# A change to a kernel

A Trainium2 kernel in raw Bass. Each change is traced through the code before it is run; then its result is given, and at the end why.

## The inputs

From the reference program:

~~~python
kernel_name = 'mk_decoder_postln_d1_seqx_r8_d3d1ed'
~~~

The reference program's inputs, by name, type and shape:

~~~text
x: float32 [64, 64, 256]
ctx_2048: float32 [64, 64, 256]
L0_attn_qkv_w: float32 [768, 256]
L0_attn_qkv_b: float32 [768]
L0_attn_out_w: float32 [256, 256]
L0_attn_out_b: float32 [256]
L0_attn_alibi_slopes: float32 [16]
L0_xattn_Wh: float32 [2, 128, 128]
L0_xattn_wg_w: float32 [256, 256]
L0_xattn_wo_w: float32 [256, 256]
L0_xattn_gn_gamma: float32 [256]
L0_xattn_gn_beta: float32 [256]
L0_ffn_gate_w: float32 [64, 256]
L0_ffn_experts_w1: float32 [64, 176, 256]
L0_ffn_experts_w2: float32 [64, 256, 176]
L0_ffn_shared_gate_up: float32 [704, 256]
L0_ffn_shared_down: float32 [256, 352]
~~~

## The kernel

This version passes the check below. Parts that the changes do not touch are left out, as marked.

~~~python
from contextlib import ExitStack
import math
import numpy as np
import concourse.bass as bass
from concourse import mybir
F32 = mybir.dt.float32
BF16 = mybir.dt.bfloat16
I32 = mybir.dt.int32
U32 = mybir.dt.uint32
ACT = mybir.ActivationFunctionType
ALU = mybir.AluOpType
AX = mybir.AxisListType.X
P = 128
B, S, D = 64, 64, 256
T = B * S
NT = T // P
H, HD = 16, 16
VD = HD + 1
RH = 2
E, I, K = 64, 176, 6
# ... lines 21 to 23 left out
SE = (0, P, SH - P)
BLOCKS = T * K // P + E
# ... lines 26 to 33 stand in the diff
ORD = NT + 1
ORDER = [8 * m + 2 * g + par for g in range(4) for m in range(2) for par in range(2)]
LN_EPS, GN_EPS = 1e-5, 1e-3
PAGE = ("need", "start", "filled", "beyond", "taken", "base", "place", "moved", "top")
# ... lines 38 to 41 left out
UW = 2 * (IM + IQ) + 2 * D
QUAD_CREDIT = {"ux_evac": 4, "silu_done": 5, "y_evac": 6}
# ... lines 44 to 50 stand in the diff
        sems = {}
        def sem(name):
            if name not in sems:
                sems[name] = ctx.enter_context(nc.semaphore(name))
            return sems[name]
        def ev(name, t):
            n = PER_TILE.get(name, 1)
            return sem(name), (t + 1 + CREDIT) * n
# ... lines 59 to 67 left out
        def tiles(eng, lags, ways=2):
            deep = -(-max(l for l, _ in lags) // ways) * ways
            for s in range(deep):
                for l, f in lags:
                    if s - l >= 0:
                        f((s - l) // ways, (s - l) % ways)
            with eng.Fori(0, (NT - deep) // ways) as i:
                for r in range(ways):
                    for l, f in lags:
                        f(i + (deep + r - l) // ways, (r - l) % ways)
            for s in range(NT, NT + deep):
                for l, f in lags:
                    if 0 <= s - l < NT:
                        f((s - l) // ways, (s - l) % ways)
        def expert_of(group, v):
            return (group & (E - 1)) + ((group >> (4 + 2 * v)) & 3) if v else group & (E - 1)
        def quad(name, q):
            return sem(name), q + 1 + QUAD_CREDIT[name]
        def quads(eng, lags, looked_up=(), table=None, per=1, top=1 << 12):
            deep = 4
            looped = eng.value_load(looped_n[0:1, 0:1], min_val=T * K // P // 8 - deep // 2, max_val=BLOCKS // 8 - deep // 2)
            def words_of(q):
                return [eng.value_load(table[0:1, bass.ds(q * per + v, 1)], min_val=0, max_val=top - 1) for v in range(per)]
            def run(k_of, wanted, words=None, then=None):
                for s in range(2):
                    word = words[s] if words else None
                    for n, (l, f) in enumerate(lags):
                        if wanted(s - l):
                            k, u = k_of(s - l), (s - l) % 2
                            if f in looked_up:
                                if word is None:
                                    word = words_of(2 * k + u)
                                f(k, u, *word)
                            else:
                                f(k, u)
                        if n == 0 and then is not None:
                            then(s)
            for g in range(deep // 2):
                run(lambda x: (x + 2 * g) // 2, lambda x: x + 2 * g >= 0)
            if looked_up:
                first_q = deep - max(l for l, f in lags if f in looked_up)
                ahead = []
                for n in range(2 * per):
                    reg = eng.alloc_register()
                    ahead.append(reg)
                    eng.reg_load(reg, table[0:1, first_q * per + n:first_q * per + n + 1])
            with eng.Fori(0, looped) as i:
                if looked_up:
                    words = [[eng.snap(ahead[r * per + v], min_val=0, max_val=top - 1) for v in range(per)] for r in range(2)]
                    def load_ahead(s):
                        for n in range(s * per, (s + 1) * per):
                            eng.reg_load(ahead[n], table[0:1, bass.ds(i * (2 * per) + (first_q + 2) * per + n, 1)])
                    run(lambda x: i + (deep + x) // 2, lambda x: True, words, load_ahead)
                else:
# ... lines 122 to 127 stand in the diff
            return consts[name][0]
        first_consts = ("ident", "wht", "wqkv", "bqk", "bv", "kpar", "rel", "causal", "slopes", "wout", "bout",
                        "tri_f")
        kc = "(c p) n -> p c n"
        ident = const("ident", a["ident"], [P, P])
# ... lines 133 to 147 left out
        beta = const("beta", a["beta"], [P, 2])
        wgate = const("wgate", a["gate_t"].rearrange(kc, p=P), [P, 2, E])
        pair = const("pair", a["pair"], [P, P])
        tri_f = const("tri_f", a["tri"], [P, P])
# ... lines 152 to 158 stand in the diff
        ones = sb("ones", [P, P], BF16)
        bqs = sb("bqs", [P, 2])
        m2 = sb("m2", [P, RH, P])
        eps = sb("eps", [P, 2])
# ... lines 163 to 169 stand in the diff
        def part(shape):
            n = math.prod(shape)
# ... lines 172 to 175 left out
        xtall = part([NT, 2, P])
# ... lines 177 to 183 left out
        bias = part([H, S])
# ... lines 185 to 214 left out
        chosen = [sb(f"chosen{u}", [P, E], BF16) for u in range(2)]
        topm = [sb(f"topm{u}", [P, 8]) for u in range(2)]
# ... lines 217 to 224 stand in the diff
        pages = [sb(f"pages{u}", [P, E]) for u in range(2)]
        taken_pages = part([NT, E])
# ... lines 227 to 229 left out
        row = [sb(f"row{u}", [P, ROW]) for u in range(4)]
# ... lines 231 to 243 left out
        packed = sb("packed", [1, BW // 4], I32)
# ... lines 245 to 259 left out
        ur = carve(8, ROW)
        uxt = carve(16, P)
        x_used[0] = NT * 2 * P
        uw = carve(8, UW)
# ... lines 264 to 274 stand in the diff
        ps_q, ps_k = ([psum[:, 0, (2 * m + i) * P:(2 * m + i + 1) * P] for m in range(2)] for i in range(2))
# ... lines 276 to 290 left out
        ps_uy = psum[:, 4:8, 0:D]
        block = ctx.enter_context(nc.Block())
        def rows(t):
            return bass.ds(t * P, P)
        def slot(buf, t):
            names = "bcd"[:len(buf.shape) - 2]
            spaced = " ".join(names)
            return buf[:, bass.ds(t, 1)].rearrange(f"p a {spaced} -> p (a {names[0]}) {' '.join(names[1:])}")
        def load(eng, dst, src, name):
            eng.dma_start(dst, src).then_inc(sem(name), 16)
        def ld(name, k, u, n=1):
            return sem(f"{name}{u}"), 16 * n * (k + 1)
# ... lines 303 to 308 left out
                eng.dma_start(junk[0:1, n:n + 1], a["ident"][0:1, n:n + 1]).then_inc(sem(name), 16)
        def two(stage):
            return lambda k, u: stage(2 * k + u // 2, u % 2)
        primed = [0]
        n_first, n_late = 16 * len(first_consts), 16 * (len(consts) - len(first_consts) + 2)
        def settle(eng):
            eng.sem_inc(sem("waits_passed"), 1)
        @block.sync
        def _(sp):
            for name in first_consts:
                sp.dma_start(consts[name][0][:], consts[name][1]).then_inc(sem("first_consts"), 16)
# ... lines 320 to 322 left out
            sp.wait_ge(sem("zeroed"), 5)
            def load_a(k, u):
                t = 2 * k + u
                sp.wait_ge(*ev("xnb_done", t - 2))
                load(sp, xn[u][:], a["x"][rows(2 * k + u), :], f"xn_ld{u}")
            def fill(k, u):
                for i in range(2):
                    sp.dma_start(listd[bass.ds((2 * (2 * k + u) + i) * FILL * P, FILL * P), :]
                                 .rearrange("(h p) n -> p h n", p=P), zeros[:]).then_inc(sem("filled"), 16)
            tiles(sp, [(0, load_a), (0, fill)])
            def load_b(k, u):
                t = 4 * k + u
                sp.wait_ge(*ev("a_added", t - 4))
                load(sp, cbt[u][:], a["ctx_t"][:, bass.ds(t * P, P)].rearrange("(c p) n -> p c n", p=P), f"cbt_ld{u}")
            tiles(sp, [(0, load_b)], ways=4)
            def load_c(k, u):
# ... lines 339 to 345 stand in the diff
                  .then_inc(sem("w_ld"), 16)
            for i in range(WS):
                if i:
                    sp.wait_ge(sem("w_ld"), 16 * i)
                load_weights(i, i)
            sp.wait_ge(sem("tables"), 1)
            with sp.Fori(1, E // WS) as k:
                for i in range(WS):
                    e = WS * k + i
                    done = sp.value_load(first[0:1, bass.ds(e - WS + 1, 1)], min_val=0, max_val=BLOCKS)
                    sp.wait_ge(sem("w_ld"), 16 * e)
                    settle(sp)
                    sp.wait_ge(sem("w_copied"), done + 4 * CREDIT)
# ... lines 359 to 372 stand in the diff
            credit(pe, "qk_ready", "v_ready", "s_ready", "pt_ready", "o_ready", "ot_ready", "r_ready",
                   "xbt_ready", "mxt_ready", "a_added", "zw_ready", "co_ready", "ct_ready",
                   "cr_ready", "x2t_ready", "lg_ready", "gu_ready", "rank_ready", "sd_ready",
                   "ux_ready", "h_ready", "y_ready")
# ... lines 377 to 381 left out
            def project_v(k, u):
                t = 2 * k + u
                pe.wait_ge(*ld("xt_ld", k, u))
# ... lines 385 to 590 left out
                m.then_inc(sem("y_ready"), 1)
            def b_up(k, u):
                q = 2 * k + u
                pe.wait_ge(*quad("ux_evac", q))
                pe.wait_ge(*quad("silu_done", q - 1))
                pe.wait_ge(*ev("w_copied", q))
# ... lines 597 to 609 left out
            def b_x_t(k, u):
                q = 2 * k + u
                pe.wait_ge(sem(f"ur_ld{u}"), 64 * (k + 1))
                pe.wait_ge(*quad("ux_evac", q - 1))
                for v in range(4):
                    for c in range(2):
                        m = pe.transpose(ps_ux[:, v // 2, (2 * (v % 2) + c) * P:(2 * (v % 2) + c + 1) * P],
                                         ur[:, 4 * u + v, c * P:(c + 1) * P], ident[:])
                m.then_inc(sem("ux_ready"), 1)
            quads(pe, [(3, b_down), (2, b_up), (1, b_x_t)])
        @block.scalar
# ... lines 621 to 627 stand in the diff
            act.wait_ge(sem("bqs_done"), 1)
            act.wait_ge(sem("vbd_zeroed"), 6)
            act.wait_ge(sem("m2_ready"), 1)
            act.activation(m2[:], ps_ot, ACT.Copy).then_inc(sem("m2_done"), 1)
# ... lines 632 to 645 left out
            def norm_apply(name, t, u, src, dst=None):
                act.wait_ge(*ev(name + "_rstd", t))
                _, _, _, _, rs, y = ln[name, u]
                act.activation(y[:] if dst is None else dst, src, ACT.Identity, bias=shift[name, u][1][:],
                               scale=rs[:]).then_inc(sem(name + "_done"), 1)
# ... lines 651 to 690 left out
            def xbt_evac(k, u):
                t = 2 * k + u
                act.wait_ge(*ev("xbt_ready", t))
                act.activation(slot(xtall, t), ps_bt, ACT.Copy).then_inc(sem("xbt_evac"), 1)
            tiles(act, [(0, xbt_evac)])
            def z_evac(k, u):
# ... lines 697 to 699 left out
                act.activation(zt[u][:], ps_z, ACT.Copy).then_inc(sem("z_evac"), 1)
            def w_evac(k, u):
# ... lines 702 to 704 left out
                act.activation(wt[u][:], ps_w, ACT.Relu).then_inc(sem("w_evac"), 1)
            def group_apply(k, u):
# ... lines 707 to 709 left out
                act.activation(ln["gn", u][5][:], ps_co, ACT.Identity, bias=pair_sh[u][:, 0:1],
                               scale=pair_rs[u][:, 0:1]).then_inc(sem("gn_done"), 1)
            def apply2(k, u):
# ... lines 713 to 719 stand in the diff
                               scale=pair_rs[own][:, 1:2]).then_inc(sem("ln2_done"), 1)
            def scale_shift(k, u):
# ... lines 722 to 724 left out
                for c in range(2):
                    q = act.activation(yt[u][:, c, :], ps_ct[:, c, :], ACT.Identity, bias=beta[:, c:c + 1],
                                       scale=gamma[:, c:c + 1])
                q.then_inc(sem("yt_done"), 1)
            def x2t_evac(k, u):
# ... lines 730 to 732 left out
                act.activation(x2t[u][:], ps_x2t, ACT.Copy).then_inc(sem("x2t_evac"), 1)
            def lg_evac(k, u):
# ... lines 735 to 737 left out
                act.activation(lg[u][:, 0:E], ps_lg, ACT.Copy).then_inc(sem("lg_evac"), 1)
            def top6_negative(k, u):
                t = 2 * k + u
                act.wait_ge(*ev("top_done", t))
                act.wait_ge(*ev("wexp_done", t - 2))
                act.activation(ntop[u][:], top[u][:, 0:1], ACT.Copy, scale=-1.0).then_inc(sem("ntop_done"), 1)
# ... lines 744 to 751 stand in the diff
                act.activation(row[u][:, D:D + K], topi[u % 2][:, 0:K], ACT.Copy).then_inc(sem("tope_done"), 1)
            def th_g(k, u):
                t = 2 * k + u
                act.wait_ge(*ev("gu_ready", t))
# ... lines 756 to 762 stand in the diff
            act.wait_ge(*ev("scattered", NT - 1))
# ... lines 764 to 780 stand in the diff
                act.wait_ge(*half("h_ready", q, 0))
# ... lines 782 to 789 left out
            def store_e(k, u):
                t = 4 * k + u
                act.wait_ge(*ev("ln3_done", t))
                act.dma_start(out[rows(t), :], ln["ln3", u][5][:]).then_inc(sem(f"out_st{u}"), 16)
            tiles(act, [(0, apply3), (0, store_e)], ways=4)
            for u in range(4):
                act.wait_ge(sem(f"out_st{u}"), 16 * (NT // 4 + 1))
        @block.gpsimd
        def _(pool):
            pool.memset(eps[:, 0:1], LN_EPS).then_inc(sem("pool_const"), 1)
# ... lines 800 to 807 stand in the diff
            pool.wait_ge(sem("first_consts"), n_first)
            def rstd(name, col, ways=2):
                def stage(k, u):
                    t = ways * k + u
                    _, _, mv, ve, rs, _ = ln[name, u]
                    pool.wait_ge(*ev(name + "_mv", t))
                    pool.tensor_tensor(ve[:], mv[:, 1:2], eps[:, col:col + 1], ALU.add).then_inc(sem(name + "_var"), 1)
                    pool.wait_ge(*ev(name + "_var", t))
                    pool.wait_ge(*ev(name + "_done", t - ways))
                    pool.tensor_tensor(rs[:], ve[:], mhalf[:], ALU.pow)
                    nm, sh_ = shift[name, u]
                    pool.tensor_tensor(nm[:], mv[:, 0:1], minus[:], ALU.mult).then_inc(sem(name + "_pow"), 1)
                    pool.wait_ge(*ev(name + "_pow", t))
                    pool.tensor_tensor(sh_[:], nm[:], rs[:], ALU.mult).then_inc(sem(name + "_rstd"), 1)
                return stage
            def add_bias(k, u):
                t = 2 * k + u
                pool.wait_ge(*ld("xn_ld", k, u))
                pool.wait_ge(*ev("ln1_sum", t - 2))
                pool.tensor_tensor(xnb[u][:], xn[u][:], bout[:], ALU.add).then_inc(sem("xnb_done"), 1)
            tiles(pool, [(0, add_bias), (2, rstd("ln1", 0))])
            pool.wait_ge(sem("filled"), 16 * 2 * NT)
            def pair_rstd(t, u):
# ... lines 831 to 838 left out
                pool.tensor_tensor(pair_sh[u][:], pair_nm[u][:], pair_rs[u][:], ALU.mult).then_inc(sem("pair_done"), 1)
            def pair(k, u):
                pair_rstd(4 * k + u, u % 2)
            def scatter(k, u):
                t = 4 * k + u
                if isinstance(t, int) and t == NT - 3:
                    pair_rstd(NT, NT % 2)
# ... lines 846 to 851 stand in the diff
                                            row[u][:], None).then_inc(sem(f"scatter{u}"), 16)
            def scatter_end(k, u):
                pool.wait_ge(sem(f"scatter{u}"), 16 * K * (k + 1))
# ... lines 855 to 869 stand in the diff
            dve.memset(zeros[:], 0.0).then_inc(sem("zeroed"), 1)
# ... lines 871 to 880 left out
            credit(dve, "k_evac", "s_read", "max_done", "centred", "rinv_done", "o_norm", "ln1_sum",
# ... lines 882 to 889 stand in the diff
                q = dve.scalar_tensor_tensor(bias[:, h, :], rel[:], slopes[:, h:h + 1], causal[:], ALU.mult, ALU.add)
# ... lines 891 to 900 left out
            def norm_mean(name, t, u, ways=2):
                _, st, mv, _, _, _ = ln[name, u]
                dve.wait_ge(*ev(name + "_stat", t))
                dve.wait_ge(*ev(name + "_done", t - ways))
                settle(dve)
                dve.bn_aggr(mv[:], st[:]).then_inc(sem(name + "_mv"), 1)
            def o_inverse(k, u):
# ... lines 908 to 910 left out
                dve.reciprocal(rinv[u][:], ps_o.rearrange("p (h d) -> p h d", d=VD)[:, :, HD]).then_inc(sem("rinv_done"), 1)
# ... lines 912 to 940 left out
            def softmax(k, u):
# ... lines 942 to 950 left out
                dve.tensor_tensor(prob[u][:], prob[u][:], mx[u][:].unsqueeze(2).to_broadcast([P, H, S]),
                                  ALU.subtract).then_inc(sem("centred"), 1)
            tiles(dve, [(0, k_evac), (0, softmax), (3, residual1), (1, o_inverse), (3, sums1), (1, o_norm), (3, mean1)])
            dve.wait_ge(sem("late_consts"), n_late)
            def copy_x1(k, u):
# ... lines 956 to 958 left out
                dve.tensor_copy(xb[u][:], slot(xall, t)).then_inc(sem("xb_done"), 1)
# ... lines 960 to 970 left out
            dve.tensor_tensor(araw[:], ps_ad, decay[:], ALU.mult).then_inc(sem("araw_done"), 1)
# ... lines 972 to 974 left out
            for b in range(2):
                half_ = slice(b * S, (b + 1) * S)
                dve.scalar_tensor_tensor(abd[half_, :, half_], araw[half_, :, :], -1.0, afloor[half_, :, :],
                                         ALU.mult, ALU.max)\
                   .then_inc(sem("abd_done"), 1)
            dve.memset(ones_f[:], 1.0)
# ... lines 981 to 986 stand in the diff
            dve.tensor_scalar(current[:], iota_e[:, 0:E], float(P), None, ALU.mult).then_inc(sem("pages_begun"), 1)
            dve.wait_ge(sem("pages_begun"), 1)
            def pair_in(name, col, ahead):
                def stage(k, u):
# ... lines 991 to 996 left out
                    dve.tensor_scalar(pair_nm[own][:, col:col + 1], mv[:, 0:1], -1.0, None, ALU.mult)                       .then_inc(sem(name + "_nm"), 1)
# ... lines 998 to 1004 left out
            def gated(k, u):
                t = 2 * k + u
                dve.wait_ge(*ev("yt_done", t))
                dve.wait_ge(*ev("w_evac", t))
                dve.wait_ge(*ev("cr_ready", t - 2))
                dve.tensor_tensor(gt[u][:], yt[u][:], wt[u][:], ALU.mult).then_inc(sem("gt_done"), 1)
            def residual2(k, u):
# ... lines 1012 to 1015 left out
                dve.tensor_tensor(r[:], ps_cr, slot(xall, t), ALU.add).then_inc(sem("ln2_sum"), 1)
# ... lines 1017 to 1022 left out
            def top6(k, u):
                t = 2 * k + u
                dve.wait_ge(*ev("lg_evac", t))
                dve.wait_ge(*ev("wexp_done", t - 2))
                settle(dve)
                dve.max(top[u][:], lg[u][:, 0:E]).then_inc(sem("top_done"), 1)
            def top6_only(k, u):
                t = 2 * k + u
                dve.wait_ge(*ev("top_done", t))
                dve.tensor_copy(topm[u][:, 0:K], top[u][:, 0:K]).then_inc(sem("topm_done"), 1)
            def top6_index(k, u):
# ... lines 1034 to 1036 left out
                dve.max_index(topi[u][:], top[u][:], lg[u][:, 0:E]).then_inc(sem("topi_done"), 1)
            def top6_out(k, u):
                t = 2 * k + u
                dve.wait_ge(*ev("topm_done", t))
                settle(dve)
                dve.match_replace(rest[u][:], topm[u][:], lg[u][:], -HUGE).then_inc(sem("rest_done"), 1)
            def top6_mask(k, u):
                t = 2 * k + u
# ... lines 1045 to 1050 stand in the diff
                dve.wait_ge(*paged("filled", t - 1))
                dve.tensor_tensor(offset[:], ps_before, fill[:], ALU.add)
                dve.tensor_tensor(after[:], ps_total, fill[:], ALU.add).then_inc(sem("rank_read"), 1)
            def page_need(k, u):
                dve.wait_ge(*ev("rank_read", 2 * k + u))
                dve.tensor_scalar(need[:], after[:], float(P), float(P), ALU.is_gt, ALU.mult).then_inc(sem("page_steps"), 1)
            def page_start(k, u):
                t = 2 * k + u
                dve.wait_ge(*paged("need", t))
                dve.tensor_tensor_scan(pages[u][:], ones_f[:], need[:], pages[1 - u][:, E - 1:E], ALU.mult, ALU.add)                   .then_inc(sem("page_steps"), 1)
            def page_filled(k, u):
                dve.tensor_tensor(fill[:], after[:], need[:], ALU.subtract).then_inc(sem("page_steps"), 1)
            def page_beyond(k, u):
                dve.wait_ge(*paged("start", 2 * k + u))
                dve.scalar_tensor_tensor(jump[:], offset[:], float(CHOSEN + P), pages[u][:], ALU.is_ge, ALU.mult)                   .then_inc(sem("page_steps"), 1)
            def page_taken(k, u):
                t = 2 * k + u
                dve.scalar_tensor_tensor(slot(taken_pages, t), after[:], float(P), pages[u][:], ALU.is_gt, ALU.mult)                   .then_inc(sem("page_steps"), 1)
            def page_base(k, u):
                t = 2 * k + u
                dve.wait_ge(*paged("beyond", t))
                dve.scalar_tensor_tensor(base[:], current[:], float(P), jump[:], ALU.add, ALU.max).then_inc(sem("page_steps"), 1)
            def page_place(k, u):
                dve.wait_ge(*paged("base", 2 * k + u))
                dve.tensor_tensor(place[:], offset[:], base[:], ALU.add).then_inc(sem("page_steps"), 1)
            def page_moved(k, u):
                t = 2 * k + u
                dve.wait_ge(*paged("taken", t))
                dve.tensor_tensor(current[:], current[:], slot(taken_pages, t), ALU.max).then_inc(sem("page_steps"), 1)
            def page_top(k, u):
# ... lines 1081 to 1083 left out
            def destinations(k, u):
                t = 4 * k + u
                dve.wait_ge(*paged("top", t))
                dve.wait_ge(*ev("scattered", t - 4))
                dve.tensor_scalar(dest[u][:], top_place[:, 0:K], float(-CHOSEN - P), None, ALU.add).then_inc(sem("dest_done"), 1)
            def shared_gate(k, u):
                t = 2 * k + u
                dve.wait_ge(*ev("th_done", t))
                dve.wait_ge(*ev("sh_done", t - 2))
                dve.scalar_tensor_tensor(sg[u], th[u], 1.0, ps_g, ALU.add, ALU.mult).then_inc(sem("sg_done"), 1)
            def shared_mul(k, u):
                t = 2 * k + u
                dve.wait_ge(*ev("sg_done", t))
                dve.wait_ge(*ev("sd_ready", t - 2))
                dve.scalar_tensor_tensor(sh[u], sg[u], 0.5, ps_u, ALU.mult, ALU.mult).then_inc(sem("sh_done"), 1)
            def add_shared(k, u):
                t = 4 * k + u
                dve.wait_ge(*ev("sd_ready", t))
                dve.wait_ge(*ev("ln2_done", t))
# ... lines 1103 to 1109 stand in the diff
                        (2, two(top6_out)), (2, two(top6_mask))], ways=4)
            steps = [0]
            def done(q):
                steps[0] += 1
                q.then_inc(sem("tab"), 1)
                dve.wait_ge(sem("tab"), steps[0])
# ... lines 1116 to 1119 left out
            dve.tensor_scalar(pages_of, count_of[:, NT - 1:NT].to_broadcast([E, E]), 1.0, None, ALU.add)               .then_inc(sem("pages_done"), 1)
# ... lines 1121 to 1127 left out
            dve.scalar_tensor_tensor(own_b, iota_b[0:E, :], starts[:, 0:1], before_b, ALU.is_ge, ALU.subtract)               .then_inc(sem("own_b_done"), 1)
            done(dve.tensor_tensor(hit_pages, hits, taken_of.unsqueeze(1).to_broadcast([E, NT, NT]), ALU.mult))
            done(dve.tensor_reduce(page_list[:, 1:ORD], hit_pages, AX, ALU.add))
            dve.tensor_scalar(page_list[:, 1:ORD], page_list[:, 1:ORD], float(-SPARE * P), None, ALU.add)               .then_inc(sem("page_list_done"), 1)
            dve.tensor_scalar(page_list[:, 0:1], iota_p[0:E, 0:1], float(P), float(-SPARE * P), ALU.mult, ALU.add)               .then_inc(sem("page_list_done"), 1)
# ... lines 1133 to 1135 left out
            dve.scalar_tensor_tensor(found, within, iota_p[0:ORD, 0:1], ps_page, ALU.is_equal, ALU.mult)               .then_inc(sem("found_done"), 1)
# ... lines 1137 to 1143 left out
            for f in (3, 2, 1):
                done(dve.tensor_tensor(steps_f[:], of_group[:, f, :], of_group[:, 0, :], ALU.subtract))
                done(dve.scalar_tensor_tensor(packed_f[:], packed_f[:], 4.0, steps_f[:], ALU.mult, ALU.add))
            done(dve.scalar_tensor_tensor(packed_f[:], packed_f[:], float(E), of_group[:, 0, :], ALU.mult, ALU.add))
            done(dve.tensor_copy(packed[:], packed_f[:]))
            dve.wait_ge(sem("order_ready"), 1)
# ... lines 1150 to 1157 stand in the diff
                dve.wait_ge(*ev("ux_ready", q))
                dve.wait_ge(*half("h_ready", q - 2, 1))
                for b in range(2):
# ... lines 1161 to 1174 stand in the diff
                    e = expert_of(group, v)
# ... lines 1176 to 1214 stand in the diff
    seen = k <= q
    gam = (np.float32(1) - np.float32(2) ** (-5 - np.arange(RH, dtype=np.float32))).astype(np.float32)
    expo = (k - np.arange(S)[:, None]).astype(np.float32)
    dec = np.where(expo[None] <= 0, gam[:, None, None] ** expo[None], 0).astype(np.float32)
    dec = dec / np.sqrt(dec.sum(-1))[:, None, :] / np.sqrt(np.float32(D // RH))
    dec_t = np.tile(dec.transpose(2, 0, 1), (2, 1, 1))
    tok = np.arange(NT)[None, :, None] * P + p[:, None, None]
    return {
# ... lines 1223 to 1227 left out
        "pair": p[:, None] % S == p[None, :] % S,
        "tri": p[:, None] < p[None, :],
# ... lines 1230 to 1236 stand in the diff
           L0_ffn_experts_w1, L0_ffn_experts_w2, L0_ffn_shared_gate_up, L0_ffn_shared_down):
    import concourse.bacc as bacc
    from concourse.bass_utils import run_bass_kernel_spmd
    rows = np.asarray(x).reshape(T, D)
# ... lines 1241 to 1276 left out
~~~

## The check

Each version is built for the chip and then run in the instruction-level simulator with its race detector on. The run must end, and the outputs must be finite and agree with the reference within bounds. A version can fail by a data race, a semaphore race, a deadlock, NaN or inf, wrong values, a read of memory that it has not written, or a refusal by the build. The simulator fills memory that was never written with NaN and refuses most reads of bytes that still belong to an earlier tile.

## Change 1, to the kernel above

~~~diff
--- before.py
+++ after.py
@@ -26,8 +26,11 @@
 FILL = 4
 BW = BLOCKS + 8
 WS = 4
-ROW = D + 2 * K
-NOWHERE = 1 << 20
+ROW = D + 16
+SUMS = 2
+EACH = 4 // SUMS
+PRIMED = 2 * EACH
+SUM_ROWS = T + P
 SPARE = BLOCKS - 1
 HUGE = 3e38
 CHOSEN = 1 << 16
@@ -44,7 +47,7 @@
 CREDIT = 6
 def decoder_layer(nc, a, out):
     listd = nc.dram_tensor("expert_rows", ((BLOCKS + 1) * P, ROW), F32, kind="Internal").ap()
-    yd = nc.dram_tensor("expert_results", (T * K, D), F32, kind="Internal").ap()
+    sums = nc.dram_tensor("expert_sums", (SUMS * SUM_ROWS, D), F32, kind="Internal").ap()
     with ExitStack() as ctx:
         def sb(name, shape, dt=F32):
             return ctx.enter_context(nc.sbuf_tensor(name, shape, dt))
@@ -122,6 +125,8 @@
                     run(lambda x: i + (deep + x) // 2, lambda x: True)
             for g in range(deep // 2):
                 run(lambda x: looped + (deep + x + 2 * g) // 2, lambda x: x + 2 * g < 0)
+        def added(q, v):
+            return sem(f"sum{v % SUMS}"), 16 * (EACH * q + v // SUMS + 1 + PRIMED)
         consts = {}
         def const(name, src, shape, dt=F32):
             consts[name] = (sb("c_" + name, shape, dt), src)
@@ -152,7 +157,8 @@
         iota_e = const("iota_e", a["iota_e"], [P, E + 4])
         iota_b = const("iota_b", a["iota_b"], [P, BW])
         iota_p = const("iota_p", a["iota_p"], [P, 1])
-        places = const("places", a["places"], [P, NT, K])
+        token = const("token", a["token"], [P, NT])
+        aside = const("aside", a["aside"], [P, 4])
         sgu = const("sgu", a["sgu_t"].rearrange(kc, p=P), [P, 2, 2 * SH])
         sdn = sb("c_sdn", [P, SC, D])
         tri = sb("tri", [P, P], BF16)
@@ -163,7 +169,7 @@
         mhalf = sb("mhalf", [P, 1])
         minus = sb("minus", [P, 1])
         zeros = sb("zeros", [P, FILL, ROW])
-        junk = sb("junk", [1, 16])
+        junk = sb("junk", [1, 24])
         xall = sb("xall", [P, NT, D])
         arena = sb("arena", [P, NT * 2 * P + 10816])
         taken = [0]
@@ -217,8 +223,8 @@
         top = [sb(f"top{u}", [P, 8]) for u in range(2)]
         topi = [sb(f"topi{u}", [P, 8], U32) for u in range(2)]
         ntop = [sb(f"ntop{u}", [P, 1]) for u in range(2)]
-        wsum, winv = (sb(n, [P, NT]) for n in ("wsum", "winv"))
-        weights = sb("weights", [P, NT, K])
+        wsum, winv = ([sb(f"{n}{u}", [P, 1]) for u in range(2)] for n in ("wsum", "winv"))
+        wexp = [sb(f"wexp{u}", [P, K]) for u in range(2)]
         pair_ve, pair_nm, pair_rs, pair_sh = ([sb(f"pair_{n}{u}", [P, 2]) for u in range(2)] for n in ("ve", "nm", "rs", "sh"))
         fill, after, offset, need, jump, base, place, current = (
             sb(n, [P, E]) for n in ("fill", "after", "offset", "need", "jump", "base", "place", "current"))
@@ -264,11 +270,13 @@
         uhm = carve(8, P)
         uhr = carve(4, P)
         uy = carve(8, D)
-        uplace = sb("uplace", [P, 4, K])
-        uplace_s = [sb(f"uplace_s{u}", [P, 4]) for u in range(2)]
+        ushare = sb("ushare", [P, 4, K])
+        uweight = [sb(f"uweight{u}", [P, 4]) for u in range(2)]
+        utoken = sb("utoken", [P, 4])
+        utaken = [sb(f"utaken{u}", [P, 4]) for u in range(2)]
         udest = [sb(f"udest{u}", [P, 4], I32) for u in range(2)]
-        y6_flat = xtall[:].rearrange("p t c n -> p (t c n)")[:, 0:4 * K * D].rearrange("p (b n) -> p b n", b=4)
-        y6 = [y6_flat[:, b, :].rearrange("p (k n) -> p k n", k=K) for b in range(4)]
+        part_flat = xtall[:].rearrange("p t c n -> p (t c n)")[:, 0:4 * SUMS * D].rearrange("p (b n) -> p b n", b=4)
+        parts = [part_flat[:, b, :].rearrange("p (a n) -> p a n", a=SUMS) for b in range(4)]
         psum = ctx.enter_context(nc.psum_tensor("psum", [P, 8, 512], F32))
         def bank(i, n=2):
             return psum[:, i, 0:n * P].rearrange("p (c n) -> p c n", c=n)
@@ -339,7 +347,13 @@
                 t = 4 * k + u
                 sp.wait_ge(*ev("zw_ready", t - 4))
                 load(sp, cn[u][:], a["ctx"][rows(t), :], f"cn_ld{u}")
-            tiles(sp, [(0, load_c)], ways=4)
+            sums_by_tile = sums.rearrange("(a t) n -> a t n", a=SUMS)
+            def clear_sums(k, u):
+                sp.dma_start(sums_by_tile[:, rows(4 * k + u), :].rearrange("a p n -> p a n"), zeros[:, 0:SUMS, 0:D])\
+                  .then_inc(sem("sums_cleared"), 16)
+            tiles(sp, [(0, load_c), (0, clear_sums)], ways=4)
+            sp.dma_start(sums_by_tile[:, T:SUM_ROWS, :].rearrange("a p n -> p a n"), zeros[:, 0:SUMS, 0:D])\
+              .then_inc(sem("sums_cleared"), 16)
             sp.wait_ge(*ev("zw_ready", NT - 1))
             def load_weights(e, i):
                 sp.dma_start(ring[:, i, :], a["w_experts"][bass.ds(e, 1)].rearrange("a p n -> (a p) n"))\
@@ -359,14 +373,13 @@
                     settle(sp)
                     load_weights(e, i)
             units = sp.value_load(units_n[0:1, 0:1], min_val=T * K // P // 8, max_val=BLOCKS // 8)
-            for u in range(2):
-                sp.wait_ge(sem(f"y_out{u}"), units * 64 + 16)
+            for v in range(SUMS):
+                sp.wait_ge(sem(f"sum{v}"), units * (32 * EACH) + 16 * PRIMED)
                 settle(sp)
             def load_e(k, u):
                 t = 4 * k + u
                 sp.wait_ge(*ev("ln3_sum", t - 4))
-                load(sp, y6[u].rearrange("p k n -> p (k n)"),
-                     yd.rearrange("(t k) n -> t (k n)", k=K)[rows(t), :], f"y6_ld{u}")
+                load(sp, parts[u], sums_by_tile[:, rows(t), :].rearrange("a p n -> p a n"), f"part_ld{u}")
             tiles(sp, [(0, load_e)], ways=4)
         @block.tensor
         def _(pe):
@@ -621,7 +634,7 @@
         def _(act):
             act.preload_act_table(ACT.Exp)
             credit(act, "v_evac", "ln1_done", "gn_done", "ln2_done", "ln3_done", "q_evac", "exp_done", "pt_evac", "ot_evac", "xbt_evac", "z_evac", "w_evac", "yt_done",
-                   "x2t_evac", "lg_evac", "ntop_done", "wexp_done", "tope_done", "th_done",
+                   "x2t_evac", "lg_evac", "ntop_done", "wexp_done", "tope_done", "weights_done", "th_done",
                    "silu_done", "y_evac")
             act.wait_ge(sem("first_consts"), n_first)
             act.activation(bqs[:], bqk[:, 0:2], ACT.Copy, scale=float(HD) ** -0.5).then_inc(sem("bqs_done"), 1)
@@ -713,7 +726,7 @@
                 t = 4 * k + u
                 act.wait_ge(*ev("scattered", t - 4))
                 act.wait_ge(*ev("xsh_done", t - 4))
-                act.activation(row[u][:, D + K:ROW], slot(places, t), ACT.Copy)
+                act.activation(row[u][:, D + 2 * K:D + 2 * K + 1], token[:, bass.ds(t, 1)], ACT.Copy)
                 act.wait_ge(*ev("pair_done", t + 1))
                 own = (u + 1) % 2
                 act.activation(row[u][:, 0:D], ln["ln2", u % 2][0][:], ACT.Identity, bias=pair_sh[own][:, 1:2],
@@ -744,8 +757,14 @@
             def w_exp(k, u):
                 t = 2 * k + u
                 act.wait_ge(*ev("ntop_done", t))
-                act.activation(slot(weights, t), top[u][:, 0:K], ACT.Exp, bias=ntop[u][:],
-                               accum_out=wsum[:, bass.ds(t, 1)]).then_inc(sem("wexp_done"), 1)
+                act.wait_ge(*ev("weights_done", t - 2))
+                act.activation(wexp[u][:], top[u][:, 0:K], ACT.Exp, bias=ntop[u][:],
+                               accum_out=wsum[u][:]).then_inc(sem("wexp_done"), 1)
+            def row_weights(k, u):
+                t = 4 * k + u
+                act.wait_ge(*ev("winv_done", t))
+                act.activation(row[u][:, D + K:D + 2 * K], wexp[u % 2][:], ACT.Copy, scale=winv[u % 2][:, 0:1])\
+                   .then_inc(sem("weights_done"), 1)
             def top6_float(k, u):
                 t = 4 * k + u
                 act.wait_ge(*ev("topi_done", t))
@@ -756,7 +775,7 @@
                 act.wait_ge(*ev("sg_done", t - 2))
                 act.activation(th[u], ps_g, ACT.Tanh, scale=0.5).then_inc(sem("th_done"), 1)
             tiles(act, [(1, two(group_apply)), (2, apply2), (0, two(z_evac)), (3, two(top6_negative)), (1, two(scale_shift)),
-                        (0, two(w_evac)), (3, two(w_exp)), (3, top6_float), (3, two(th_g)), (2, two(x2t_evac)),
+                        (0, two(w_evac)), (3, two(w_exp)), (3, top6_float), (3, two(th_g)), (3, row_weights), (2, two(x2t_evac)),
                         (2, two(lg_evac))], ways=4)
             act.preload_act_table(ACT.Silu)
             act.wait_ge(sem("tables"), 1)
@@ -764,17 +783,21 @@
             def load_rows(k, u, *pages_of_two):
                 q = 2 * k + u
                 act.wait_ge(*ev("ux_ready", q - 2))
-                act.wait_ge(*ev("uplace_done", q - 2))
+                act.wait_ge(*ev("ushare_done", q - 2))
+                act.wait_ge(*ev("utoken_done", q - 2))
                 settle(act)
                 for v in range(4):
                     word = pages_of_two[v // 2]
                     page = word >> 8 if v % 2 else word & 255
                     act.dma_start(ur[:, 4 * u + v, :], listd[bass.ds(page * P, P), :]).then_inc(sem(f"ur_ld{u}"), 16)
             def y_evac(k, u):
-                act.wait_ge(*ev("y_ready", 2 * k + u))
-                act.wait_ge(sem(f"y_out{u}"), 64 * k + 16)
-                act.activation(uy[:, 4 * u:4 * u + 2, :], ps_uy[:, 0:2, :], ACT.Copy)
-                act.activation(uy[:, 4 * u + 2:4 * u + 4, :], ps_uy[:, 2:4, :], ACT.Copy).then_inc(sem("y_evac"), 1)
+                q = 2 * k + u
+                act.wait_ge(*ev("y_ready", q))
+                act.wait_ge(*ev("uweight_done", q))
+                for v in range(4):
+                    act.wait_ge(*added(q - 2, v))
+                    m = act.activation(uy[:, 4 * u + v, :], ps_uy[:, v, :], ACT.Copy, scale=uweight[u][:, v:v + 1])
+                m.then_inc(sem("y_evac"), 1)
             def silu(k, u):
                 q = 2 * k + u
                 act.wait_ge(*ev("y_ready", q - 2))
@@ -800,8 +823,8 @@
             pool.memset(eps[:, 1:2], GN_EPS).then_inc(sem("pool_const"), 1)
             pool.memset(mhalf[:], -0.5).then_inc(sem("pool_const"), 1)
             pool.memset(minus[:], -1.0).then_inc(sem("pool_const"), 1)
-            for h in range(2):
-                pool.dma_start(junk[0:1, 12 + h:13 + h], a["ident"][0:1, h:h + 1]).then_inc(sem(f"y_out{h}"), 16)
+            for h in range(SUMS * PRIMED):
+                pool.dma_start(junk[0:1, 12 + h:13 + h], a["ident"][0:1, h:h + 1]).then_inc(sem(f"sum{h % SUMS}"), 16)
             pool.wait_ge(sem("pool_const"), 4)
             credit(pool, "xnb_done", "ln1_rstd", "ln3_rstd", "scattered", "ln1_var", "ln3_var", "ln1_pow", "ln3_pow",
                    "pair_pow", "pair_done")
@@ -846,6 +869,7 @@
                 pool.wait_ge(*ev("ln2_done", t))
                 pool.wait_ge(*ev("dest_done", t))
                 pool.wait_ge(*ev("tope_done", t))
+                pool.wait_ge(*ev("weights_done", t))
                 settle(pool)
                 for j in range(K):
                     pool.indirect_dma_start(listd, bass.IndirectOffsetOnAxis(ap=dest[u][:, j:j + 1], axis=0),
@@ -855,15 +879,17 @@
                 pool.sem_inc(sem("scattered"), 1)
             tiles(pool, [(1, pair), (4, scatter), (5, scatter_end)], ways=4)
             pool.wait_ge(sem("tables"), 1)
-            def scatter_result(k, u):
+            pool.wait_ge(sem("sums_cleared"), 16 * (NT + 1))
+            def add_result(k, u):
                 q = 2 * k + u
                 pool.wait_ge(*ev("udest_done", q))
                 pool.wait_ge(*quad("y_evac", q))
-                settle(pool)
                 for v in range(4):
-                    pool.indirect_dma_start(yd, bass.IndirectOffsetOnAxis(ap=udest[u][:, v:v + 1], axis=0), uy[:, 4 * u + v, :],
-                                            None, bounds_check=T * K - 1, oob_is_err=False).then_inc(sem(f"y_out{u}"), 16)
-            quads(pool, [(3, scatter_result)])
+                    pool.wait_ge(*added(q - (v < SUMS), (v - SUMS) % 4))
+                    settle(pool)
+                    pool.indirect_dma_start(sums, bass.IndirectOffsetOnAxis(ap=udest[u][:, v:v + 1], axis=0), uy[:, 4 * u + v, :],
+                                            None, compute_op=ALU.add).then_inc(sem(f"sum{v % SUMS}"), 16)
+            quads(pool, [(3, add_result)])
             tiles(pool, [(0, rstd("ln3", 0, 4))], ways=4)
         @block.vector
         def _(dve):
@@ -882,8 +908,8 @@
                    "ln1_stat", "ln1_mv", "mxt_evac", "gn_stat", "gn_mv", "gt_done",
                    "ln2_sum", "ln2_stat", "ln2_mv", "top_done", "topi_done",
                    "gn_nm", "ln2_nm", "topm_done", "rest_done", "mask_done", "page_steps",
-                   "rank_read", "dest_done", "sg_done", "sh_done", "xsh_done", "xb_done", "ux_evac", "w_copied",
-                   "udest_done", "uplace_done", "uplaces_done", "ln3_sum", "ln3_stat", "ln3_mv")
+                   "winv_done", "rank_read", "dest_done", "sg_done", "sh_done", "xsh_done", "xb_done", "ux_evac", "w_copied",
+                   "udest_done", "ushare_done", "utoken_done", "uweight_done", "utaken_done", "ln3_sum", "ln3_stat", "ln3_mv")
             dve.wait_ge(sem("first_consts"), n_first)
             dve.scalar_tensor_tensor(tri[:], ident[:], float(CHOSEN), tri_f[:], ALU.mult, ALU.add).then_inc(sem("zeroed"), 1)
             for h in range(H):
@@ -981,6 +1007,8 @@
             for u in range(2):
                 dve.memset(lg[u][:, E:E + 2], HUGE)
                 dve.memset(topm[u][:, K:8], HUGE)
+                for h in range(2):
+                    dve.memset(row[2 * u + h][:, D + 2 * K:ROW], 0.0)
                 dve.memset(pair_ve[u][:], 1.0)
                 dve.memset(pair_nm[u][:], 0.0)
             dve.memset(pages[1][:], float((E - 1) * P))
@@ -1045,6 +1073,11 @@
                 dve.wait_ge(*ev("rest_done", t))
                 dve.wait_ge(*ev("rank_ready", t - 2))
                 dve.tensor_scalar(chosen[u][:], rest[u][:, 0:E], -HUGE / 2, None, ALU.is_le).then_inc(sem("mask_done"), 1)
+            def weight_sum(k, u):
+                t = 2 * k + u
+                dve.wait_ge(*ev("wexp_done", t))
+                dve.wait_ge(*ev("weights_done", t - 2))
+                dve.reciprocal(winv[u][:], wsum[u][:]).then_inc(sem("winv_done"), 1)
             def page_offsets(k, u):
                 t = 2 * k + u
                 dve.wait_ge(*ev("rank_ready", t))
@@ -1103,7 +1136,7 @@
                 dve.tensor_tensor(slot(xall, t), ps_sd, row[u][:, 0:D], ALU.add).then_inc(sem("xsh_done"), 1)
             tiles(dve, [(5, add_shared), (3, two(page_offsets)), (3, two(page_need)), (1, two(gated)), (3, two(page_start)),
                         (3, two(page_filled)), (3, two(page_beyond)), (3, two(page_taken)), (3, two(page_base)),
-                        (3, two(page_place)), (3, two(page_moved)), (3, two(page_top)), (3, destinations),
+                        (3, two(page_place)), (3, two(page_moved)), (3, two(page_top)), (3, destinations), (3, two(weight_sum)),
                         (3, two(shared_gate)), (1, two(residual2)), (0, two(group_sums)), (3, two(shared_mul)),
                         (1, two(sums2)), (0, two(group_mean)), (2, two(top6)), (0, pair_in("gn", 0, 0)), (1, two(mean2)),
                         (2, two(top6_only)), (2, two(top6_index)), (1, pair_in("ln2", 1, 1)),
@@ -1150,8 +1183,6 @@
             done(dve.tensor_scalar(order_f[:], ps_order[0:1, :], 1.0 / P, float(SPARE), ALU.mult, ALU.add))
             by_two = order_f[:].rearrange("p (g f) -> p f g", f=2)
             done(dve.scalar_tensor_tensor(order[:], by_two[:, 1, :], 256.0, by_two[:, 0, :], ALU.mult, ALU.add))
-            done(dve.reciprocal(winv[:], wsum[:]))
-            done(dve.tensor_tensor(weights[:], weights[:], winv[:].unsqueeze(2).to_broadcast([P, NT, K]), ALU.mult))
             dve.sem_inc(sem("tables"), 1)
             def ux_evac(k, u):
                 q = 2 * k + u
@@ -1161,14 +1192,19 @@
                     m = dve.tensor_copy(uxt[:, 8 * u + 4 * b:8 * u + 4 * b + 4, :],
                                         ps_ux[:, b, :].rearrange("p (c n) -> p c n", c=4))
                 m.then_inc(sem("ux_evac"), 1)
-            def place_mul(k, u, group):
+            def block_share(k, u, group):
                 dve.wait_ge(sem(f"ur_ld{u}"), 64 * (k + 1))
-                dve.wait_ge(*ev("uplaces_done", 2 * k + u - 1))
+                dve.wait_ge(*ev("uweight_done", 2 * k + u - 1))
                 for v in range(4):
                     e = expert_of(group, v)
-                    m = dve.scalar_tensor_tensor(uplace[:, v, :], ur[:, 4 * u + v, D:D + K], iota_e[:, bass.ds(e, 1)],
-                                                 ur[:, 4 * u + v, D + K:ROW], ALU.is_equal, ALU.mult)
-                m.then_inc(sem("uplace_done"), 1)
+                    m = dve.scalar_tensor_tensor(ushare[:, v, :], ur[:, 4 * u + v, D:D + K], iota_e[:, bass.ds(e, 1)],
+                                                 ur[:, 4 * u + v, D + K:D + 2 * K], ALU.is_equal, ALU.mult)
+                m.then_inc(sem("ushare_done"), 1)
+            def block_token(k, u):
+                dve.wait_ge(sem(f"ur_ld{u}"), 64 * (k + 1))
+                dve.wait_ge(*ev("utaken_done", 2 * k + u - 1))
+                dve.tensor_scalar(utoken[:], ur[:, 4 * u:4 * u + 4, D + 2 * K], aside[:, 0:1], None, ALU.subtract)\
+                   .then_inc(sem("utoken_done"), 1)
             def copy_weights(k, u, group):
                 dve.wait_ge(*ev("y_ready", 2 * k + u - 2))
                 for v in range(4):
@@ -1176,39 +1212,44 @@
                     dve.wait_ge(sem("w_ld"), 16 * e + 16)
                     dve.tensor_copy(uw[:, 4 * u + v, :], ring[:, bass.ds(e & (WS - 1), 1), :].rearrange("p a n -> p (a n)"))\
                        .then_inc(sem("w_copied"), 1)
-            def place_sum(k, u):
+            def block_weight(k, u):
                 q = 2 * k + u
-                dve.wait_ge(*ev("uplace_done", q))
-                dve.wait_ge(*ev("udest_done", q - 2))
-                dve.tensor_reduce(uplace_s[u][:], uplace[:], AX, ALU.add).then_inc(sem("uplaces_done"), 1)
-            def place_int(k, u):
-                dve.wait_ge(*ev("uplaces_done", 2 * k + u))
-                dve.wait_ge(sem(f"y_out{u}"), 64 * k + 16)
-                dve.tensor_scalar(udest[u][:], uplace_s[u][:], float(NOWHERE), None, ALU.add)\
-                   .then_inc(sem("udest_done"), 1)
-            quads(dve, [(2, ux_evac), (1, place_mul), (1, place_sum), (1, copy_weights), (2, place_int)],
-                  (copy_weights, place_mul), packed)
-            def add_slot(j):
+                dve.wait_ge(*ev("ushare_done", q))
+                dve.wait_ge(*quad("y_evac", q - 2))
+                dve.tensor_reduce(uweight[u][:], ushare[:], AX, ALU.add).then_inc(sem("uweight_done"), 1)
+            def block_taken(k, u):
+                q = 2 * k + u
+                dve.wait_ge(*ev("uweight_done", q))
+                dve.wait_ge(*ev("utoken_done", q))
+                dve.scalar_tensor_tensor(utaken[u][:], uweight[u][:], 0.0, utoken[:], ALU.is_gt, ALU.mult)\
+                   .then_inc(sem("utaken_done"), 1)
+            def block_dest(k, u):
+                q = 2 * k + u
+                dve.wait_ge(*ev("utaken_done", q))
+                for v in range(4):
+                    dve.wait_ge(*added(q - 2, v))
+                settle(dve)
+                dve.tensor_tensor(udest[u][:], utaken[u][:], aside[:], ALU.add).then_inc(sem("udest_done"), 1)
+            quads(dve, [(2, ux_evac), (1, block_share), (1, block_token), (1, block_weight), (1, copy_weights),
+                        (1, block_taken), (2, block_dest)], (copy_weights, block_share), packed)
+            def add_part(j):
                 def stage(k, u):
                     t = 4 * k + u
                     r = ln["ln3", u][0]
                     if j == 0:
-                        dve.wait_ge(*ld("y6_ld", k, u))
+                        dve.wait_ge(*ld("part_ld", k, u))
                         dve.wait_ge(*ev("ln3_done", t - 4))
                     else:
-                        dve.wait_ge(sem(f"e_chain{u % 2}"), (K - 1) * (2 * k + u // 2) + j)
-                    dve.scalar_tensor_tensor(r[:], y6[u][:, j, :], weights[:, bass.ds(t, 1), j:j + 1]
-                                             .rearrange("p a k -> p (a k)"), r[:] if j else slot(xall, t),
-                                             ALU.mult, ALU.add)\
-                       .then_inc(sem(f"e_chain{u % 2}" if j < K - 1 else "ln3_sum"), 1)
+                        dve.wait_ge(sem(f"e_chain{u % 2}"), (SUMS - 1) * (2 * k + u // 2) + j)
+                    dve.tensor_tensor(r[:], parts[u][:, j, :], r[:] if j else slot(xall, t), ALU.add)\
+                       .then_inc(sem(f"e_chain{u % 2}" if j < SUMS - 1 else "ln3_sum"), 1)
                 return stage
             def sums3(k, u):
                 dve.wait_ge(*ev("ln3_sum", 4 * k + u))
                 norm_sums("ln3", 4 * k + u, u, ln["ln3", u][0][:])
             def mean3(k, u):
                 norm_mean("ln3", 4 * k + u, u, 4)
-            tiles(dve, [(2, sums3), (0, add_slot(0)), (1, add_slot(3)), (2, mean3), (0, add_slot(1)), (1, add_slot(4)),
-                        (0, add_slot(2)), (1, add_slot(5))], ways=4)
+            tiles(dve, [(2, sums3), (0, add_part(0)), (1, add_part(1)), (2, mean3)], ways=4)
 def _shape_constants():
     p = np.arange(P)
     q, k = p[:, None] % S, np.arange(S)[None, :]
@@ -1230,7 +1271,8 @@
         "iota_b": np.broadcast_to(np.arange(BW), (P, BW)),
         "iota_p": p[:, None],
         "iota_e": np.broadcast_to(np.arange(E + 4), (P, E + 4)),
-        "places": tok * K + np.arange(K) - NOWHERE,
+        "token": tok[:, :, 0],
+        "aside": T + p[:, None] + np.arange(4)[None, :] % SUMS * SUM_ROWS,
     }
 def kernel(x, ctx_2048, L0_attn_qkv_w, L0_attn_qkv_b, L0_attn_out_w, L0_attn_out_b, L0_attn_alibi_slopes,
            L0_xattn_Wh, L0_xattn_wg_w, L0_xattn_wo_w, L0_xattn_gn_gamma, L0_xattn_gn_beta, L0_ffn_gate_w,
~~~

### Trace

1. Hunks in order.
- Constants: ROW 268 to 272; SUMS=2, EACH=2, PRIMED=4, SUM_ROWS=4224; NOWHERE goes.
- DRAM `yd` becomes `sums` (8448 x 256). New `added` on sem `sum0`/`sum1`.
- Consts: `places` becomes `token`, `aside`. `junk` is 24 wide.
- `wsum`, `winv`, `wexp` are two-deep. `weights` goes. New `ushare`, `uweight`, `utoken`, `utaken`, `parts`.
- SP: `clear_sums`, final waits, `load_e`.
- ACT: token column, `w_exp`, `row_weights`, `load_rows`, `y_evac`.
- Pool: eight priming DMAs, scatter wait, `add_result`.
- DVE: credits, row memset, `weight_sum`, `block_*`, `add_part`. Two table steps go.
- Host constants change.

2. Space and names. `zeros` and `row` grow 64 B each and `junk` 32 B, while `weights` and `places` free 768 B each, so SBUF shrinks. `ring` takes 3584 words, `ur` 2176 and `uxt` 2048, 7808 in all, against the 8192 where `x_used` is reset. `parts` covers words 0..2047 of `xtall`, a prefix of what `y6` covered. The priming writes columns 12..19 of `junk`, each distinct. The credit lists hold `winv_done`, `ushare_done`, `utoken_done`, `uweight_done`, `utaken_done` and `weights_done`.

3. Are the constants right? `tok[:, :, 0]` is [P, NT], value t*128+p. `np.arange(4)[None, :] % SUMS * SUM_ROWS` evaluates left to right to 0, 4224, 0, 4224, so `aside` is 4096+p plus that. Taken: token-(4096+p)+aside[v] = token+(v%2)*4224. Not taken: 4096+p+(v%2)*4224. The largest is 8447, the last row, and all are exact in fp32.

4. Can one accumulating DMA name a row twice, where the Trainium skill (DMA: Bandwidth & Descriptors) says only one addend lands? A page belongs to one expert and a token chooses an expert once; untaken rows are separated by p. A zero-filled row has weight 0, so `ALU.is_gt` against 0.0 sends it aside. Could a page be visited twice, harmless before and double now? Padding points at SPARE=255. Extra pages number fewer than 192, so real pages end at 254, and page 255 holds only zeros. The order table's middle lines are left out.

5. Are the accumulations serial per array? At q=0, v=0 waits `added(-1,2)` = 16*(-2+1+1+4) = 64, the four primes. v=2 waits `added(0,0)` = 80, the first add. v=1 and v=3 mirror this on `sum1`. At q=10, v=0 waits 16*(18+2+4)=384, and 20 adds plus 4 primes give 384. So each add starts after the previous one on its array landed, and the two arrays share no row. SP's end wait is units*64+64, and a unit makes 4 adds per array, 64. It matches.

6. Clearing: 32 tiles plus one tail DMA increment `sums_cleared`, and Pool waits 16*33. Every row of both arrays is written, since the tail covers T..T+127. `zeros[:, 0:SUMS, 0:D]` lies inside [4, 272]. The total is the only value waited for. SP reads `sums` after both final sums, which come after Pool's wait.

7. Buffers in the quads. `uy[4u+v]` is rewritten after `added(q-2, v)`. `udest[u]` is rewritten after all four `added(q-2, v)`. `uweight[u]` is rewritten after `y_evac(q-2)`. `ushare` waits `uweight_done(q-1)`, `utoken` waits `utaken_done(q-1)`. `utaken[u]` at q has no wait on `udest_done(q-2)`. Is it exposed? `block_dest(q-2)` stands one step earlier on DVE, and `block_taken(q)` waits for `uweight_done(q)`, an increment of a later DVE instruction. DVE is a strict FIFO, so that read is over.

8. Can the new DVE wait deadlock? At DVE step s, `block_weight(s-1)` waits `y_evac(s-3)`. That needs `y_ready(s-3)`, which `copy_weights(s-1)` needs anyway, `uweight_done(s-3)` from step s-2, and `added(s-5)`, whose destination came at step s-3. If ACT passes a `load_rows(s+1)` first, it needs `ushare_done(s-1)` and `utoken_done(s-1)`, both placed before `block_weight`. The ACT lag list is left out; no cycle shows in what is printed.

9. Row words. DVE memsets columns 268..271 and ACT writes 268 before its `pair_done` wait. Is the memset ordered before it? `group_apply` sits at lag 1 and `apply2` at lag 2, and the earlier group result depends on DVE work after the memset through Pool. Ordered. Columns 262..267 are written after `winv_done(t)`, and Pool waits `weights_done(t)`. ACT `row_weights(t)` and DVE `weight_sum(t)` are both at step t+3. The DVE stages ahead of `weight_sum` need `yt_done(t+2)`, which ACT issues earlier in that step, so no cycle.

10. `w_exp` waits `weights_done(t-2)` before overwriting `wexp` and `wsum`, and `winv` is guarded the same way. `scale=uweight[u][:, v:v + 1]` is a [P,1] pointer, a form ACTIVATE takes; whether Copy differs here the Trainium skill does not say. Accumulation is issued from Pool, the software queue the skill requires. PSUM is read by ACT, one bank per v, after `y_ready`.

11. Early values of `added` on ACT and DVE: q=0 waits 16 and 32, q=1 waits 48 and 64. Four priming DMAs share each semaphore with nothing between them, so, unless DVE and ACT have another order with them, 16, 32 and 48 can be met by any mixture of their increments. Does anything rest on it? No data does: for q below 2 the buffers are fresh, and Pool waits the full 64 before its first add. From q=2 the values are 80 and up, each reached by one serial add. This is the one place where a strict reading of a semaphore race could apply, if DVE and ACT have no other order with the primes.

12. `add_part`: j=0 writes r and increments `e_chain`, j=1 waits 2k+u//2+1, one increment per tile. At t=0 it is 1, at t=31 (k=7, u=3) it is 16. `load_e` waits `ln3_sum(t-4)` before reusing a part.

13. Weighing. Indices, counts, clears and buffer reuse all close. The riskiest new access is the read-modify-write of `sums`, closed by `pool.wait_ge(*added(q - (v < SUMS), (v - SUMS) % 4))`. What remains is the possible ambiguity of the primed waits, a semaphore race at worst but guarding no data. The forecast is that the version passes, with that as the chief doubt.

Verdict before the run: it passes the check (chance of passing: 62 in 100).

### Result

The version passed the check. It also gave the right result on a Trainium2 chip.

## Why change 1 passed

A near version failed with a data race:

~~~text
RaceCondition: Single-core race (core 0)
READ(utaken) without proper synchronization with prior op WRITE(utaken) which is DVE instruction #1481, but this READ is only synchronized with DVE instructions through #1476.
Prior Instruction I-6258 : DVE TensorScalarPtr wait:S[utoken_done]>=8 out=[dt.float32@utaken_set:[[4, 128], [1, 4]]] in=[dt.float32@uweight1_set:[[4, 128], [1, 4]], 0, dt.float32@utoken_set:[[4, 128], [1, 4]]] op0=AluOpType.is_gt reverse0=False op1=AluOpType.mult reverse1=False apply_transpose=False is_tensor_scalar_addr=False is_scalar_tensor_tensor=True is_tensor_tensor_scan=False negate_second_output=False  update:S[utaken_done]++1
[cut]
~~~

From that version to this one:

~~~diff
--- before.py
+++ after.py
@@ -274,5 +274,5 @@
         uweight = [sb(f"uweight{u}", [P, 4]) for u in range(2)]
         utoken = sb("utoken", [P, 4])
-        utaken = sb("utaken", [P, 4])
+        utaken = [sb(f"utaken{u}", [P, 4]) for u in range(2)]
         udest = [sb(f"udest{u}", [P, 4], I32) for u in range(2)]
         part_flat = xtall[:].rearrange("p t c n -> p (t c n)")[:, 0:4 * SUMS * D].rearrange("p (b n) -> p b n", b=4)
@@ -1222,5 +1222,5 @@
                 dve.wait_ge(*ev("uweight_done", q))
                 dve.wait_ge(*ev("utoken_done", q))
-                dve.scalar_tensor_tensor(utaken[:], uweight[u][:], 0.0, utoken[:], ALU.is_gt, ALU.mult)\
+                dve.scalar_tensor_tensor(utaken[u][:], uweight[u][:], 0.0, utoken[:], ALU.is_gt, ALU.mult)\
                    .then_inc(sem("utaken_done"), 1)
             def block_dest(k, u):
@@ -1230,5 +1230,5 @@
                     dve.wait_ge(*added(q - 2, v))
                 settle(dve)
-                dve.tensor_tensor(udest[u][:], utaken[:], aside[:], ALU.add).then_inc(sem("udest_done"), 1)
+                dve.tensor_tensor(udest[u][:], utaken[u][:], aside[:], ALU.add).then_inc(sem("udest_done"), 1)
             quads(dve, [(2, ux_evac), (1, block_share), (1, block_token), (1, block_weight), (1, copy_weights),
                         (1, block_taken), (2, block_dest)], (copy_weights, block_share), packed)
~~~

The easiest break is `utaken` between its writer and reader. In each step `quads` runs `(1, block_taken)` before `(2, block_dest)`, so `block_taken(q+1)` writes before `block_dest(q)` reads, and of the `utaken` writes that read waits only for `ev("utaken_done", q)`; its other waits, `added(q - 2, v)`, are for `udest`. The line `utaken = [sb(f"utaken{u}", [P, 4]) for u in range(2)]` puts the two quads in different buffers.

The next write of the same buffer, `block_taken(q+2)`, falls one step after `block_dest(q)`. It waits for `uweight_done(q+2)`, the increment of a DVE instruction that stands after that read.

The near version had one `utaken`. Its message names the write that waits `S[utoken_done]>=8` and reads `uweight1_set`. With a credit of 6, 8 means q=1, so it is `block_taken(1)`. The unprinted reader is likely `block_dest(0)`, whose wait value is 7; it is synchronised only through #1476, not #1481. Waiting longer would not make the data right: by program order quad 0 would take quad 1's rows. That wrong result on a chip is likely, not run.

The rule applied is the message's: a read must be synchronised with the prior write of the same bytes. The stage order comes from the code.

The trace in hindsight. Step 7 decided it: it placed `block_dest(q-2)` one step before `block_taken(q)` and closed the reuse with the wait for `uweight_done(q)`. It did not state why two buffers are needed, namely that `block_taken(q+1)` precedes `block_dest(q)`. 

The result settles step 11's doubt for the checker: the waits of 16, 32 and 48 on the primed `sum0` and `sum1` were not reported. It also settles step 10's: `ACT.Copy` with a [P,1] scale was accepted and, on the chip, gave the right result. Steps 4 and 8 rested partly on left-out lines, the order table and the ACT lag list. In the runs made, no wrong sum and no deadlock came of them.

To carry over. When a software-pipelined stage is split into a writer at lag 1 listed before its reader at lag 2, check that the value between them has two buffers, and that the write two quads later is ordered after the old read, by a wait on that read or on a compute instruction placed after it on its engine, or by an explicit drain.
